# A change to a kernel

A Trainium2 kernel in raw Bass. Each change is traced through the code before it is run; then its result is given, and at the end why.

## The inputs

From the reference program:

~~~python
kernel_name = 'mk_decoder_preln_d4_seqx_r8_b6c9bd'
~~~

The reference program's inputs, by name, type and shape:

~~~text
x: float32 [16, 64, 256]
ctx_512: float32 [16, 64, 64]
L0_attn_Wq: float32 [192, 256]
L0_attn_Wk: float32 [192, 256]
L0_attn_Wv: float32 [384, 256]
L0_attn_Wb: float32 [6, 256]
L0_attn_Wa: float32 [6, 256]
L0_attn_A_log: float32 [6]
L0_attn_dt_bias: float32 [6]
L0_attn_conv_wq: float32 [192, 4]
L0_attn_conv_wk: float32 [192, 4]
L0_attn_conv_wv: float32 [384, 4]
L0_attn_Wg: float32 [384, 256]
L0_attn_norm_w: float32 [64]
L0_attn_Wo: float32 [256, 384]
L0_ffn_gate_w: float32 [256, 8]
L0_ffn_fc1_w: float32 [8, 256, 256]
L0_ffn_fc1_b: float32 [8, 256]
L0_ffn_fc2_w: float32 [8, 256, 256]
L0_ffn_fc2_b: float32 [8, 256]
L0_ffn_alpha: float32 [8]
L1_attn_Wa: float32 [64, 256]
L1_attn_ba: float32 [64]
L1_attn_Wb: float32 [64, 256]
L1_attn_bb: float32 [64]
L1_attn_Wout: float32 [256, 64]
L1_attn_bout: float32 [256]
L1_xattn_Wq: float32 [2048, 256]
L1_xattn_w_kc_q: float32 [16, 128, 192]
L1_xattn_w_kc_kv: float32 [16, 128, 64]
L1_xattn_W_qr: float32 [16, 192, 64]
L1_xattn_W_kr: float32 [16, 64, 64]
L1_xattn_Wo: float32 [256, 2048]
L1_ffn_Wg: float32 [8, 256, 256]
L1_ffn_Wu: float32 [8, 256, 256]
L1_ffn_Wd: float32 [8, 256, 256]
L1_ffn_Ga: float32 [2, 256, 64]
L1_ffn_Gb: float32 [2, 64, 256]
L1_ffn_Ua: float32 [2, 256, 64]
L1_ffn_Ub: float32 [2, 64, 256]
L1_ffn_Da: float32 [2, 256, 64]
L1_ffn_Db: float32 [2, 64, 256]
L1_ffn_Wr: float32 [256, 8]
L1_ffn_temperature: float32 [1]
L2_attn_Wq: float32 [16, 256, 16]
L2_attn_bq: float32 [16, 16]
L2_attn_Wk: float32 [16, 256, 16]
L2_attn_bk: float32 [16, 16]
L2_attn_Wv: float32 [16, 256, 16]
L2_attn_bv: float32 [16, 16]
L2_attn_Wo: float32 [256, 256]
L2_attn_bo: float32 [256]
L2_xattn_Wq: float32 [2048, 256]
L2_xattn_w_kc_q: float32 [16, 128, 192]
L2_xattn_w_kc_kv: float32 [16, 128, 64]
L2_xattn_W_qr: float32 [16, 192, 64]
L2_xattn_W_kr: float32 [16, 64, 64]
L2_xattn_Wo: float32 [256, 2048]
L2_ffn_weight: float32 [256, 256]
L2_ffn_scale: float32 [256]
L2_ffn_expert_masks: float32 [32, 256, 256]
L2_ffn_router_w: float32 [32, 256]
L3_attn_Wq_a: float32 [256, 192]
L3_attn_q_norm_w: float32 [192]
L3_attn_Wq_b: float32 [192, 3072]
L3_attn_Wk_rope: float32 [256, 64]
L3_attn_Wkv_a: float32 [256, 64]
L3_attn_kv_norm_w: float32 [64]
L3_attn_Wkv_b: float32 [64, 4096]
L3_attn_Wo: float32 [2048, 256]
L3_ffn_A: float32 [8, 64, 256]
L3_ffn_Bw: float32 [8, 256, 64]
L3_ffn_Wg: float32 [8, 256]
~~~

## The kernel

This version passes the check below. Parts that the changes do not touch are left out, as marked.

~~~python
from contextlib import ExitStack, contextmanager
import concourse.bass as bass
from concourse import mybir
P = 128
BATCH, SEQ, D = 16, 64, 256
TOK = BATCH * SEQ
NT = TOK // P
KC = D // P
BANK = 512
EPS_LN = 1e-5
ALU = mybir.AluOpType
ACT = mybir.ActivationFunctionType
AX = mybir.AxisListType
F32 = mybir.dt.float32
BF16 = mybir.dt.bfloat16
F32R = mybir.dt.float32r
U32 = mybir.dt.uint32
I32 = mybir.dt.int32
W_COLS = (16256, 2056, 8488, 16776, 15384, 2312, 14976, 16384, 16128, 2056, 2064)
STAGES = list(range(11))
class Region:
    def __init__(self, tensor, cols):
        self.tensor, self.cols, self.at = tensor, cols, 0
    def take(self, *dims, rows=P, dt=F32):
        n = 1
        for d in dims:
            n *= d
        words = (n + 1) // 2 if dt == BF16 else n
        assert self.at + words <= self.cols, (self.at, words, self.cols)
        ap = self.tensor[0:rows, self.at:self.at + words]
        self.at += words
        if dt not in (F32, F32R):
            ap = ap.bitcast(dt)
        if len(dims) > 1:
            names = "abcde"[:len(dims)]
            ap = ap.rearrange("p (" + " ".join(names) + ") -> p " + " ".join(names),
                              **{c: d for c, d in zip(names[1:], dims[1:])})
        return ap
    def clear(self):
        self.at = 0
class Named:
    pass
class Kit:
    @contextmanager
    def stage(self, *names):
        nc = self.nc
        self.serial += 1
        named = {n: nc.alloc_semaphore(f"{n}_{self.serial}") for n in names}
        if self.former:
            nc.clear_and_free_semaphores(self.former)
        self.former = list(named.values())
        with nc.Block() as block:
            yield block, named
class Chain:
    def __init__(self, eng, sem):
        self.eng, self.sem, self.n = eng, sem, 0
# ... lines 57 to 65 left out
def bc(ap, dim, n):
    lst = [list(p) for p in ap.ap]
    lst.insert(dim, [0, n])
    return bass.AP(tensor=ap.tensor, offset=ap.offset, ap=lst)
def beginning(k, scratch, load):
    nc = k.nc
    arrived = [f"x{i}" for i in range(NT // 2)]
    with k.stage("zeroed", "ident", "causal_in", "rev_in", "halves", *arrived, *NORM_SEMS) as (block, s):
# ... lines 74 to 130 left out
def norm_scale(k, s, act, i, grouped=False):
    nc = k.nc
    act.wait_ge(s["n_shift"], i + 1)
    for j in (2 * i, 2 * i + 1):
        to, of = k.h[:, j, :], k.x[:, j, :]
        if grouped:
            to = to.rearrange("p (g n d) -> p n g d", g=GQA_G, d=GQA_D)
            of = of.rearrange("p (n g d) -> p n g d", g=GQA_G, d=GQA_D)
        nc.scalar.activation(to, of, ACT.Identity, bias=k.nshift[:, j:j + 1],
# ... lines 140 to 165 left out
def load_L1_attn(k, w, sem):
    d, eng = k.dram, k.nc.sync
    w.wab = w.region.take(KC, P)
    w.wout = w.region.take(D, rows=64)
    w.bias = w.region.take(2, rows=64)
    w.bout = w.region.take(D)
    eng.dma_start(w.wab, d["L1_attn_WabT"].rearrange("(c p) s -> p c s", p=P)).then_inc(sem, 16)
    eng.dma_start(w.wout, d["L1_attn_WoutT"]).then_inc(sem, 16)
    eng.dma_start(w.bias, d["L1_attn_bab"]).then_inc(sem, 16)
    eng.dma_start(w.bout, row_on_all(d["L1_attn_bout"])).then_inc(sem, 16)
    return 64
def row_on_all(ap, n=P):
    return bass.AP(tensor=ap.tensor, offset=ap.offset, ap=[[0, n]] + [list(p) for p in ap.ap])
GQA_KV, GQA_G, GQA_D = 8, 4, 8
def load_gqa(k, w, sem):
    d, eng = k.dram, k.nc.sync
    w.keys = w.region.take(2, NT, SEQ)
    w.vt = w.region.take(BATCH, GQA_KV * GQA_D)
    w.gmask = w.region.take(2 * GQA_G)
    for half in range(2):
        for kv in range(4):
            rows = slice(64 * half + 8 * kv, 64 * half + 8 * kv + 8)
            for b in range(2):
                eng.dma_start(w.keys[rows, b, :, :].rearrange("p j t -> p (j t)"),
                              d["ctxK"][2 * b + kv % 2, :, 2 * half + kv // 2, :]).then_inc(sem, 16)
    for half in range(2):
        eng.dma_start(w.vt[64 * half:64 * half + 64, :, :], d["ctx_512"].rearrange("b t d -> t b d")).then_inc(sem, 16)
    eng.dma_start(w.gmask, d["const_gmask"]).then_inc(sem, 16)
    return 16 * (16 + 3)
def stage_gqa(k, w):
    nc, ps, x = k.nc, k.ps, k.x
    k.work.clear()
    mask = k.work.take(2, 4)
    kb = k.work.take(BATCH, 4, SEQ)
    qa = k.work.take(3, 2, GQA_G, SEQ)
    vb = k.work.take(BATCH, 4, 2, 16)
    pT = k.work.take(2, 4, GQA_G * SEQ)
    po = k.work.take(2, GQA_G, P)
    mx = k.work.take(2, 2, 16)
    rs = k.work.take(2, GQA_KV * GQA_G)
    o = k.work.take(2, D)
    scale = float(GQA_D) ** -0.5
    lows = (slice(32, 40), slice(96, 104))
    def out_bank():
        return ps[:, 7, :].rearrange("p (g n e) -> p g n e", n=GQA_KV, e=16)
    def lift(eng, copy, s, j, half):
        eng.wait_ge(s["topped"], j + 1)
        copy(qa[lows[half], j % 3, :, :, :].rearrange("p b g q -> p b (g q)"), bc(ps[lows[half], 6, 0:D], 1, 2)).then_inc(s["lifted"], 1)
    def pull(eng, copy, s, j):
        eng.wait_ge(s["pv"], 2 * j + 2)
        if j >= 2:
            eng.wait_ge(s["home"], j - 1)
        copy(po[:, j % 2, :, :].rearrange("p g (b q) -> p b g q", b=2),
             ps[:, 7, :].rearrange("p (b g q) -> p b g q", b=2, g=GQA_G)).then_inc(s["pulled"], 1)
    with k.stage("masked", "minus", "keyed", "vzero", "vones", "vals", "asked", "queried", "scored", "maxed", "topped", "lifted",
                 "crossed", "expd", "pv", "pulled", "home", "rsum", "normed", "added", *NORM_SEMS) as (block, s):
        @block.tensor
        def _(pe):
            def ask(j):
                if j:
                    pe.wait_ge(s["queried"], j)
                for g in range(GQA_G):
                    for half in range(2):
                        at = 64 * g + 32 * half
                        last = nc.tensor.matmul(ps[64 * half:64 * half + 32, 6, g * P:(g + 1) * P], k.h[:, j, at:at + 32],
                                                k.ident, start=True, stop=True, tile_position=(0, 64 * half))
                last.then_inc(s["asked"], 1)
            def scores(j, gp):
                pe.wait_ge(s["queried"], j + 1)
                pe.wait_ge(s["keyed"], j + 1)
                if 2 * j + gp:
                    pe.wait_ge(s["maxed"], 2 * j + gp)
                for b in range(2):
                    for half in range(2):
                        rows = slice(64 * half, 64 * half + 32)
                        last = nc.tensor.matmul(ps[:, half, b * D:(b + 1) * D],
                                                qa[rows, j % 3, b, 2 * gp:2 * gp + 2, :].rearrange("p g q -> p (g q)"),
                                                kb[rows, 2 * j + b, :, :].rearrange("p n t -> p (n t)"),
                                                start=True, stop=True, tile_position=(64 * half, 0))
                last.then_inc(s["scored"], 1)
            def tops(j):
                pe.wait_ge(s["maxed"], 2 * j + 2)
                pe.wait_ge(s["queried"], min(j + 2, NT))
                if j:
                    pe.wait_ge(s["lifted"], 2 * j)
                for gp in range(2):
                    for half in range(2):
                        last = nc.tensor.matmul(ps[lows[half], 6, gp * P:(gp + 1) * P], mx[:, j % 2, gp, 8 * half:8 * half + 8],
                                                k.ident, start=True, stop=True, tile_position=(0, 64 * half + 32))
                last.then_inc(s["topped"], 1)
            def cross(j, b):
                pe.wait_ge(s["lifted"], 2 * j + 2)
                if j:
                    pe.wait_ge(s["expd"], 2 * j - 1 + b)
                for pair in range(2):
                    for half in range(2):
                        rows = slice(64 * half, 64 * half + 40)
                        last = nc.tensor.matmul(ps[:, 2 + 2 * b + half, pair * D:(pair + 1) * D],
                                                kb[rows, 2 * j + b, 2 * pair:2 * pair + 2, :].rearrange("p n t -> p (n t)"),
                                                qa[rows, j % 3, b, :, :].rearrange("p g q -> p (g q)"),
                                                start=True, stop=True, tile_position=(64 * half, 0))
                last.then_inc(s["crossed"], 1)
            def weigh(j, b):
                pe.wait_ge(s["expd"], 2 * j + b + 1)
                if j == 0:
                    pe.wait_ge(s["vals"], 2)
                    pe.wait_ge(s["vones"], 2)
                elif b == 0:
                    pe.wait_ge(s["normed"], j)
                for m in range(4):
                    last = nc.tensor.matmul(ps[32 * m:32 * m + 32, 7, b * D:(b + 1) * D],
                                            vb[:, 2 * j + b, m, :, :].rearrange("p n e -> p (n e)"), pT[:, b, m, :],
                                            start=True, stop=True, tile_position=(0, 32 * m))
                last.then_inc(s["pv"], 1)
            def bring(j):
                pe.wait_ge(s["pulled"], j + 1)
                for g in range(GQA_G):
# ... lines 283 to 285 left out
            hold(k, 2, 8)
            for t in range(NT + 2):
                if t < NT:
                    scores(t, 0)
                if t == 0:
                    hold(k, 4, 6)
# ... lines 292 to 301 left out
                if t == 0:
                    hold(k, 4, 3)
                if 1 <= t <= NT:
                    weigh(t - 1, 0)
                if t < NT:
                    tops(t)
                if 1 <= t <= NT:
                    weigh(t - 1, 1)
            for i in range(NT // 2):
                norm_turn(k, s, pe, i, (0, 1))
        @block.gpsimd
        def _(pool):
            def spread(j):
                nc.gpsimd.tensor_tensor(kb[:, 2 * j:2 * j + 2, :, :], bc(w.keys[:, :, j, :], 2, 4), bc(mask, 3, SEQ),
                                        ALU.mult).then_inc(s["keyed"], 1)
            nc.gpsimd.memset(w.keys[96:128, :, :, :], -1.0).then_inc(s["minus"], 1)
            pool.wait_ge(w.sem, w.loaded)
            pool.wait_ge(s["minus"], 2)
            pool.wait_ge(s["masked"], 3)
            spread(0)
            nc.gpsimd.memset(vb, 0.0).then_inc(s["vzero"], 1)
            spread(1)
            pool.wait_ge(s["vzero"], 1)
            pool.wait_ge(s["keyed"], 2)
            for g in range(2):
                nc.gpsimd.memset(vb[64 * g:64 * g + 64, :, :, g, 8:9], 1.0).then_inc(s["vones"], 1)
            pool.wait_ge(s["vones"], 2)
            for j in range(2, NT):
                spread(j)
        @block.scalar
        def _(act):
            def query(j):
                act.wait_ge(s["asked"], j + 1)
                if j >= 3:
                    act.wait_ge(s["crossed"], 2 * j - 4)
                nc.scalar.copy(qa[0:96, j % 3, :, :, :].rearrange("p b g q -> p g b q"),
                               ps[0:96, 6, :].rearrange("p (g b q) -> p g b q", g=GQA_G, b=2)).then_inc(s["queried"], 1)
            def exps(j, b):
                act.wait_ge(s["crossed"], 2 * j + b + 1)
                if j:
                    act.wait_ge(s["pv"], 2 * j - 1 + b)
                nc.scalar.activation(pT[:, b, :, :].rearrange("p m q -> p (m q)"),
                                     ps[:, 2 + 2 * b:4 + 2 * b, :].rearrange("p a q -> p (a q)"), ACT.Exp,
                                     scale=scale).then_inc(s["expd"], 1)
            query(0)
            for t in range(NT + 1):
                if t:
                    exps(t - 1, 0)
# ... lines 350 to 355 left out
                if t == 0:
                    act.wait_ge(w.sem, w.loaded)
                    act.wait_ge(s["vzero"], 1)
                    for g in range(2):
                        r = slice(64 * g, 64 * g + 64)
                        nc.scalar.copy(vb[r, :, :, g, 0:8], w.vt[r, :, :].rearrange("p b (m n d) -> p b m n d", n=2, d=8)[:, :, :, g, :]).then_inc(s["vals"], 1)
# ... lines 362 to 372 left out
        def _(dve):
            def top(j, gp):
                dve.wait_ge(s["scored"], 2 * j + gp + 1)
                if j >= 2:
                    dve.wait_ge(s["topped"], j - 1)
                nc.vector.tensor_reduce(mx[:, j % 2, gp, :], ps[:, 0:2, :].rearrange("p a (n t) -> p (a n) t", t=SEQ), AX.X,
                                        ALU.max).then_inc(s["maxed"], 1)
            def finish(j):
# ... lines 381 to 383 left out
                nc.vector.tensor_tensor(o[:, j % 2, :].rearrange("p (n g d) -> p g n d", g=GQA_G, d=GQA_D), out_bank()[:, :, :, 0:8],
                                        bc(rs[:, j % 2, :].rearrange("p (g n) -> p g n", n=GQA_KV), 3, 8), ALU.mult).then_inc(s["normed"], 1)
                dve.wait_ge(s["normed"], j + 1)
                nc.vector.tensor_tensor(x[:, j, :], x[:, j, :], o[:, j % 2, :], ALU.add).then_inc(s["added"], 1)
            def front(i):
                dve.wait_ge(s["added"], 2 * i + 2)
                norm_front(k, s, dve, i)
            nc.vector.memset(w.keys[32:64, :, :, :], -1.0).then_inc(s["minus"], 1)
            dve.wait_ge(w.sem, w.loaded)
            nc.vector.tensor_tensor(mask, bc(w.gmask[:, 0:4], 1, 2), bc(w.gmask[:, 4:8], 1, 2), ALU.add).then_inc(s["masked"], 1)
            dve.wait_ge(s["masked"], 1)
            for rows in (slice(32, 64), slice(96, 128)):
                nc.vector.tensor_copy(mask[rows, :, :].rearrange("p b n -> p (b n)"), k.ident[rows, rows.start:rows.start + 8]).then_inc(s["masked"], 1)
            for t in range(NT + 2):
                if t < NT:
                    top(t, 0)
                if t >= 2:
                    finish(t - 2)
                if t == NT:
                    pull(dve, nc.vector.tensor_copy, s, NT - 1)
                if t < NT:
                    top(t, 1)
# ... lines 406 to 412 left out
NH, DH = 16, 64
# ... lines 414 to 417 left out
        rows, u, cols = key
# ... lines 419 to 434 left out
CORE_SEMS = ("narrowed", "q_proj", "q_ready", "scored", "maxed", "centred", "expd", "summed", "recip", "probs", "turned",
             "copied", "pv", "ctx", "out", "added", *NORM_SEMS)
def attend(k, block, s, t, key_rows, q_of, q_hooks, scale, causal=None, turn_banks=(2, 3), turned=True, lag=2):
    nc, ps, x = k.nc, k.ps, k.x
    @block.tensor
    def _(pe):
        def scores(h):
# ... lines 442 to 448 left out
            for b in range(BATCH):
                tok, at = b * SEQ, (b // 2) * SEQ
                last = nc.tensor.matmul(ps[64 * (b % 2):64 * (b % 2) + 64, 4 + hh, at:at + SEQ],
                                        q_of(h)[:, tok:tok + SEQ], t.kk[r0:r1, tok:tok + SEQ],
                                        start=causal is None, stop=True, skip_group_check=causal is not None,
                                        tile_position=(r0, 64 * (b % 2)))
            last.then_inc(s["scored"], 1)
# ... lines 456 to 500 left out
        else:
            hold(k, 6, 10)
# ... lines 503 to 537 left out
    def _(dve):
# ... lines 539 to 547 left out
        for h in range(NH + lag):
# ... lines 549 to 557 left out
            dve.wait_ge(s["scored"], g + 1)
            nc.vector.tensor_reduce(mx, sc, AX.X, ALU.max).then_inc(s["maxed"], 1)
            dve.wait_ge(s["maxed"], g + 1)
# ... lines 561 to 575 left out
def load_latent_cross(k, w, sem, L):
    d, eng = k.dram, k.nc.sync
    r = w.region
# ... lines 579 to 594 left out
        of = d["const_rope192"]
# ... lines 596 to 604 left out
        rows = slice(64 * hh, 64 * hh + 64)
# ... lines 606 to 614 left out
def fold_cross(k, w, t, c1, qf):
    nc, ps = k.nc, k.ps
# ... lines 617 to 619 left out
    with k.stage("czero", "vzero", "vals", "c1", "c1s", "pm", "pms", "qf", "qfs", "rope", "dup", "kkT", "kks") as (block, s):
        @block.tensor
        def _(pe):
            pe.wait_ge(w.sem, w.loaded)
            def first_products(g):
                if g >= 2:
                    pe.wait_ge(s["c1s"], g - 1)
                for p in range(2):
                    for tile, apart, at_row, width, first in ((0, 64, 0, 64, 0), (1, 64, 0, 64, 96), (2, 32, 0, 32, 64), (2, 32, 64, 32, 160)):
                        at = (3 * p + tile) * DH
                        for e in range(2):
                            r, to = slice(64 * e, 64 * e + 64), at_row + apart * e
                            last = nc.tensor.matmul(ps[to:to + width, 5 * (g % 2) + e, at:at + DH], w.qr[r, 2 * g + p, first:first + width],
                                                    w.kr[r, 2 * g + p, :], start=True, stop=True, tile_position=(64 * e, to))
                last.then_inc(s["c1"], 1)
            def output_products(g):
                if g:
                    pe.wait_ge(s["pms"], g)
                for i in range(4):
                    h = 4 * g + i
                    last = nc.tensor.matmul(ps[64 * (h % 2):64 * (h % 2) + 64, 2, (i // 2) * D:(i // 2 + 1) * D],
                                            w.kckv[:, h, :], w.wo[:, h, :], start=True, stop=True,
                                            tile_position=(0, 64 * (h % 2)))
# ... lines 643 to 664 left out
        def _(pool):
            nc.gpsimd.memset(c1, 0.0).then_inc(s["czero"], 1)
            nc.gpsimd.memset(t.kvt, 0.0).then_inc(s["vzero"], 1)
# ... lines 668 to 683 left out
        def _(dve):
# ... lines 685 to 695 left out
            dve.wait_ge(s["vzero"], 1)
            for jj in range(2):
                rows = slice(64 * jj, 64 * jj + 64)
                nc.vector.tensor_copy(t.kvt[rows, :, jj, :], w.raw[rows, :, :]).then_inc(s["vals"], 1)
# ... lines 700 to 708 left out
            for jp in range(4):
                at = (jp % 2) * 256
                nc.vector.tensor_copy(kkv[:, jp], ps[:, 6 + jp // 2, at:at + 256].rearrange("p (b j t) -> p b j t", b=2, j=2)).then_inc(s["kks"], 1)
def stage_L1_both(k, w):
    nc, ps = k.nc, k.ps
# ... lines 714 to 724 left out
    S = 64
    turned_in = (6, 7)
    with k.stage("proj", "tanh", "cut", "scan", "out", "hb", "xh", "xs", "vzero", "vals", "c1", "c1s", "c2", "c2s", "nf", "nfs",
                 "pm", "pms", "rope", "kkT", "kks", *NORM_SEMS) as (block, s):
        @block.tensor
        def _(pe):
# ... lines 731 to 736 left out
            def turned_keys():
                pe.wait_ge(s["rope"], 4)
                for n in range(8):
                    for half in range(2):
                        last = nc.tensor.matmul(ps[64 * half:64 * half + 64, 6 + n // 4, (n % 4) * P:(n % 4 + 1) * P],
                                                w.raw[:, n, :], k.ident, start=True, stop=True, tile_position=(0, 64 * half))
                last.then_inc(s["kkT"], 1)
            def first_products(g):
                if g:
                    pe.wait_ge(s["c1s"], g)
                for half in range(2):
                    for i in range(4):
                        h = 4 * g + i
                        r = slice(64 * (h % 2), 64 * (h % 2) + 64)
                        at = (2 * half + i // 2) * DH
                        last = nc.tensor.matmul(ps[0:96, h % 2, at:at + DH], w.qr[r, h // 2, half * 96:(half + 1) * 96],
                                                w.kr[r, h // 2, :], start=True, stop=True, tile_position=(64 * (h % 2), 0))
# ... lines 754 to 772 left out
            def output_products(g):
                if g:
                    pe.wait_ge(s["pms"], g)
                for i in range(4):
                    h = 4 * g + i
                    last = nc.tensor.matmul(ps[64 * (h % 2):64 * (h % 2) + 64, 2, (i // 2) * D:(i // 2 + 1) * D],
                                            w.kckv[:, h, :], w.wo[:, h, :], start=True, stop=True,
                                            tile_position=(0, 64 * (h % 2)))
# ... lines 781 to 787 left out
            hold(k, 4, 10)
# ... lines 789 to 863 left out
        def _(pool):
            nc.gpsimd.memset(kvt, 0.0).then_inc(s["vzero"], 1)
# ... lines 866 to 870 left out
        def _(dve):
# ... lines 872 to 886 left out
            dve.wait_ge(s["vzero"], 1)
            for jj in range(2):
                rows = slice(64 * jj, 64 * jj + 64)
                nc.vector.tensor_copy(kvt[rows, :, jj, :], w.raw[rows, :, :]).then_inc(s["vals"], 1)
# ... lines 891 to 897 left out
            for jp in range(4):
                at = (jp % 2) * 256
                nc.vector.tensor_copy(kkv[:, jp], ps[:, 6 + jp // 2, at:at + 256].rearrange("p (b j t) -> p b j t", b=2, j=2)).then_inc(s["kks"], 1)
# ... lines 901 to 914 left out
    w.region.clear()
    t = Latent(w.region, w.region, kk, kvt, pm, w.region)
    qb = w.region.take(2, TOK)
    with k.stage(*CORE_SEMS) as (block, s):
# ... lines 919 to 926 left out
        def act_q(act, h):
            u, half = divmod(h, 2)
            act.wait_ge(s["q_proj"], h + 1)
            if u >= 2:
                act.wait_ge(s["scored"], 2 * u - 2)
# ... lines 932 to 938 left out
    nc, ps = k.nc, k.ps
# ... lines 940 to 951 left out
        more = Region(room.enter_context(nc.sbuf_tensor("cross_2", [P, cols], F32, side="left")), cols)
        rounded = Region(room.enter_context(nc.sbuf_tensor("rounded_6", [P, rounded_cols], F32R, side="left")), rounded_cols)
        attend_L2(k, w, qf, pm, kvt, c1, kk, more, rounded)
def attend_L2(k, w, qf, pm, kvt, c1, kk, more, rounded):
    nc, ps = k.nc, k.ps
    t = Named()
    t.kk, t.kvt, t.pm = kk, kvt, pm
    own = qf.rearrange("p u c a q -> p (u c a q)").rearrange("p (u n) -> p u n", n=TOK)
# ... lines 960 to 975 left out
    with k.stage("h_top", "h_rest", "w_top", "w_rest", "cosed", "sined", "roped", *CORE_SEMS) as (block, s):
# ... lines 977 to 1037 left out
        def copy_q(act, v):
            u, part = divmod(v, 4)
            act.wait_ge(s["narrowed"], v + 1)
            if u >= 2:
                act.wait_ge(s["scored"], 2 * u - 2)
# ... lines 1043 to 1070 left out
def load_L3_attn(k, w, sem):
    d, eng, r = k.dram, k.nc.sync, w.region
# ... lines 1073 to 1075 left out
    w.mark = r.at
# ... lines 1077 to 1094 left out
    of = d["const_rope64T"]
    eng.dma_start(w.ropeT[:, 0, :], of[:, 0, :]).then_inc(sem, 16)
    for n in range(4):
        rows = slice(32, 64) if n < 2 else slice(0, 32)
        eng.dma_start(w.ropeT[32 * n:32 * n + 32, 1, :], of[rows, 1, :]).then_inc(sem, 16)
    of = d[p + "q_norm_w"]
# ... lines 1101 to 1106 left out
def stage_L3_attn(k, w):
    nc, ps = k.nc, k.ps
# ... lines 1109 to 1123 left out
    with k.stage("sorted", "lat", "sq", "mean", "std", "rstd", "qn", "dup", "kvn", "kra", "krb", "vzero", "t_qn", "t_km", "c_qn", "c_km",
# ... lines 1125 to 1136 left out
        def values(eng, copy, jj):
            rows = slice(64 * jj, 64 * jj + 64)
            eng.wait_ge(s["t_kv"], 1)
            eng.wait_ge(s["vzero"], 1)
            copy(kvt[rows, :, jj, :], ps[rows, 3, :].rearrange("p (n d) -> p n d", d=DH)).then_inc(s["kvs"], 1)
        @block.tensor
        def _(pe):
# ... lines 1144 to 1160 left out
            hold(k, 7, 10)
# ... lines 1162 to 1166 left out
        def _(pool):
            pool.wait_ge(w.sem, w.loaded)
            for made, loaded in ((rot, w.rot), (w.low[0:64], w.rot_low)):
                to = made.rearrange("p u (n e q) -> p u n e q", n=2, e=2)
                of = loaded.rearrange("p (u e) (n q) -> p u e n q", e=2, n=2)
                for e in range(2):
                    for n in range(2):
                        nc.gpsimd.tensor_copy(to[:, :, n, e, :], of[:, :, e, n, :]).then_inc(s["sorted"], 1)
            nc.gpsimd.memset(kvt, 0.0).then_inc(s["vzero"], 1)
        @block.scalar
        def _(act):
# ... lines 1178 to 1202 left out
            copied(act, lambda to, of, by: nc.scalar.activation(to, of, ACT.Copy, scale=by), nc.scalar.copy, 0)
# ... lines 1204 to 1207 left out
        def _(dve):
# ... lines 1209 to 1227 left out
            copied(dve, lambda to, of, by: nc.vector.tensor_scalar(to, of, by, None, ALU.mult), nc.vector.tensor_copy, 1)
            values(dve, nc.vector.tensor_copy, 1)
    w.region.at = w.mark
    t = Latent(w.region, w.region, kk, kvt, w.pm, Region(k.h.rearrange("p j d -> p (j d)"), NT * D))
    cs = w.region.take(2, BANK)
    by_seq = lambda ap: ap.rearrange("p (b t) -> p b t", t=SEQ)
    with k.stage("r_proj", "n_proj", "q_top", "cosed", "sined", *CORE_SEMS) as (block, s):
        def place(v):
            return v // 2, slice((v % 2) * BANK, (v % 2 + 1) * BANK)
        def projected(pe, v):
# ... lines 1238 to 1244 left out
            for to, made in ((0, "r_proj"), (1, "n_proj")):
                rows = slice(64 * to, 64 * to + 64)
                nc.tensor.matmul(ps[:, (2 * (v % 2), 1)[to], :], w.low[rows, u, :], qnT[rows, 1, tok], start=False, stop=True,
                                 tile_position=(64 * to, 0)).then_inc(s[made], 1)
        def act_q(act, v):
            u, tok = place(v)
            act.wait_ge(s["n_proj"], v + 1)
            if u >= 2:
                act.wait_ge(s["scored"], 2 * u - 2)
            for e in range(2):
                nc.scalar.copy(qb[0:64, 2 * (u % 2) + e, tok], ps[64 * e:64 * e + 64, 1, :]).then_inc(s["q_top"], 1)
        def dve_q(dve, v):
# ... lines 1257 to 1260 left out
            for to, of in ((slice(0, 64), slice(64, 128)), (slice(64, 128), slice(0, 64))):
                nc.vector.tensor_tensor(by_seq(sn[to, v % 2, :]), by_seq(ps[of, 2 * (v % 2), :]), bc(w.ropeT[of, 1, :], 1, 8),
# ... lines 1263 to 1282 left out
def pick_first(k, chain, vals, f, sel, picked=None):
    nc = k.nc
    E = vals.shape[-1]
    chain.step(nc.vector.tensor_reduce(f.mx, vals, AX.X, ALU.max))
    chain.step(nc.vector.tensor_tensor(f.eq, vals, bc(f.mx, 2, E), ALU.is_equal))
# ... lines 1288 to 1310 left out
def hold(k, bank, n):
    for _ in range(n):
        k.nc.tensor.matmul(k.ps[:, bank, :], k.ident16, k.causal, start=True, stop=True)
def load_L0_ffn(k, w, sem):
    d, eng, r = k.dram, k.nc.sync, w.region
# ... lines 1316 to 1326 left out
def stage_L0_ffn(k, w):
    nc, ps, x, E = k.nc, k.ps, k.x, 8
# ... lines 1329 to 1340 left out
    with k.stage("h_top", "h_rest", "w_top", "w_rest", "logits", "shifted", "exps", "chain", "comb", "combT", "cT", "h1", "gelu", "a_top", "a_rest", "d_top", "d_rest", "y", "acc", "bias", "biased",
# ... lines 1342 to 1481 left out
def load_L1_ffn(k, w, sem):
    d, eng, r = k.dram, k.nc.sync, w.region
# ... lines 1484 to 1496 left out
def stage_L1_ffn(k, w):
    import math
    nc, ps, x, E = k.nc, k.ps, k.x, 8
# ... lines 1500 to 1513 left out
    with k.stage("h_top", "h_rest", "w_top", "w_rest", "low", "lowed", "logits", "z", "sig", "dist", "expd", "chain", "gu", "silu", "mid", "a_top", "a_rest", "d_top", "d_rest", "y", "acc",
# ... lines 1515 to 1685 left out
def load_L2_ffn(k, w, sem):
    d, eng, r = k.dram, k.nc.sync, w.region
    w.mask = r.take(32, KC, D)
# ... lines 1689 to 1693 left out
    for e in range(32):
        eng.dma_start(w.mask[:, e], d[p + "masksT"][e].rearrange("(c p) o -> p c o", p=P)).then_inc(sem, 16)
# ... lines 1696 to 1699 left out
def stage_L2_ffn(k, w):
    nc, ps, x, h, E = k.nc, k.ps, k.x, k.h, 32
# ... lines 1702 to 1710 left out
    before, every = r.take(P, dt=BF16), r.take(P, dt=BF16)
    number = r.take(BLOCKS)
    place = r.take(NT, E)
    count, nblk, ends, base, one = (r.take(E) for _ in range(5))
# ... lines 1715 to 1720 left out
    flat = w.mask.rearrange("p e c o -> p (e c o)")
    by_group = lambda t: t.rearrange("(g n p) d -> g p n d", n=GROUP, p=P)
    sorted_in, sorted_out = by_group(k.sorted_in), by_group(k.sorted_out)
    with k.stage("logits", "shifted", "exps", "chain", "ternary", "masked", "order", "sel", "ranks", "spots", "table",
# ... lines 1725 to 1729 left out
        def _(pe):
# ... lines 1731 to 1739 left out
            def apply(b):
                pe.wait_ge(s["sortedT"], b + 1)
                pe.wait_ge(s["masked"], 2 * b + 2)
                if b >= 4:
                    pe.wait_ge(s["ys"], b - 3)
                for c in range(KC):
                    for half in range(2):
                        own = slice(ROWS * half, ROWS * half + ROWS)
                        last = nc.tensor.matmul(ps[own, 4 + b % 4, 0:D], sortedT[:, b % TURNED, c, own],
                                                weight[:, (2 * b + half) % WEIGHTS, c, :],
                                                start=c == 0, stop=c == KC - 1, tile_position=(0, ROWS * half))
                last.then_inc(s["y"], 1)
            def fold_nope(g):
                if g >= 2:
                    pe.wait_ge(s["noped"], g - 1)
                for a, (first, to) in enumerate(((0, 0), (P, 64))):
                    for i in range(4):
                        last = nc.tensor.matmul(ps[to:P, 2 + g % 2, (a * 4 + i) * DH:(a * 4 + i + 1) * DH],
                                                k.next.qnT[:, 4 * g + i, first:first + P - to], k.next.kT[:, 4 * g + i, :],
                                                start=True, stop=True, tile_position=(0, to))
                last.then_inc(s["nope"], 1)
            def fold_out(g):
                if g >= 2:
                    pe.wait_ge(s["pms"], g - 1)
                for i in range(4):
                    at = 4 * g + i
                    last = nc.tensor.matmul(ps[64 * (at % 2):64 * (at % 2) + 64, g % 2, (i // 2) * D:(i // 2 + 1) * D],
                                            k.next.vT[:, at, :], k.next.wo[:, at, :], start=True, stop=True,
                                            tile_position=(0, 64 * (at % 2)))
# ... lines 1769 to 1779 left out
            hold(k, 4, 36)
            pe.wait_ge(k.next.sem, k.next.loaded)
            for g in range(4):
                fold_nope(g)
                fold_out(g)
            pe.wait_ge(s["noped"], 4)
            pe.wait_ge(s["pms"], 4)
            turn(0)
            turn(1)
            for b in range(TILES):
                if b + 2 < TILES:
                    turn(b + 2)
                apply(b)
            for i in range(NT // 2):
                norm_turn(k, s, pe, i, (0, 1))
        @block.scalar
        def _(act):
            act.wait_ge(s["shifted"], 1)
            nc.scalar.activation(pr, pr, ACT.Exp).then_inc(s["exps"], 1)
            def copy_turned(b):
                act.wait_ge(s["sorted"], b + 1)
                if b >= TURNED:
                    act.wait_ge(s["y"], b - TURNED + 1)
                nc.scalar.copy(sortedT[:, b % TURNED].rearrange("p c t -> p (c t)"), ps[:, b % 4, 0:KC * P]).then_inc(s["sortedT"], 1)
            for g in range(4):
                act.wait_ge(s["nope"], g + 1)
# ... lines 1806 to 1856 left out
        def _(dve):
# ... lines 1858 to 1860 left out
            for at in range(0, BLOCKS, 32):
                n = min(32, BLOCKS - at)
                chain.step(nc.vector.tensor_scalar(number[:, at:at + n], k.rev[:, 0:n], -1.0, 32.0 + at, ALU.mult, ALU.add))
# ... lines 1864 to 1890 left out
            for b in range(BLOCKS):
                at = nc.vector.value_load(table[0:1, b:b + 1], min_val=0, max_val=(E - 1) * KC * D)
                if b >= WEIGHTS:
                    dve.wait_ge(s["y"], (b - WEIGHTS) // 2 + 1)
                nc.vector.tensor_tensor(weight[:, b % WEIGHTS].rearrange("p c o -> p (c o)"), flat[:, bass.ds(at, KC * D)],
                                        w.wT.rearrange("p c o -> p (c o)"), ALU.mult).then_inc(s["masked"], 1)
# ... lines 1897 to 1906 left out
def load_L3_ffn(k, w, sem):
    d, eng, r = k.dram, k.nc.sync, w.region
# ... lines 1909 to 1914 left out
def stage_L3_ffn(k, w):
    nc, ps, x, E, R = k.nc, k.ps, k.x, 8, 64
# ... lines 1917 to 1923 left out
    with k.stage("logits", "shifted", "exps", "chain", "low", "kept", "turned", "copied", "y", "added") as (block, s):
# ... lines 1925 to 1978 left out
def load_L2_attn(k, w, sem):
    d, eng, r = k.dram, k.nc.sync, w.region
# ... lines 1981 to 1990 left out
def stage_L2_attn(k, w):
    nc, ps, x = k.nc, k.ps, k.x
# ... lines 1993 to 2001 left out
    with k.stage("bk", "qk", "queries", "keys", "xb", "v", "vzero", "vals", "scored", "maxed", "centred", "expd", "summed", "recip", "probs", "turned", "copied", "pv",
# ... lines 2003 to 2009 left out
        def _(pe):
# ... lines 2011 to 2018 left out
            for b in range(BATCH):
                if b % 8 == 0:
                    pe.wait_ge(s["queries"], b // 8 + 1)
                for g in range(2):
                    for c in range(KC):
                        last = nc.tensor.matmul(ps[64 * g:64 * g + 64, b // 4, (b % 4) * P:(b % 4 + 1) * P],
                                                k.hT[:, c, b * SEQ:(b + 1) * SEQ], w.v[:, c, g * P:(g + 1) * P],
                                                start=c == 0, stop=c == KC - 1, tile_position=(0, 64 * g))
                if b % 4 == 3:
                    last.then_inc(s["v"], 1)
            def scores(u):
                c, i = divmod(u, 4)
                at = 6 * (u % 2)
                if u == 0:
                    pe.wait_ge(s["vals"], 4)
# ... lines 2034 to 2037 left out
                for bank in range(2):
                    nc.tensor.matmul(ps[:, at + bank, :], k.ident16, k.causal, start=True, stop=False, skip_group_check=True)
                for b in range(BATCH):
                    j = b // 2
                    last = nc.tensor.matmul(ps[64 * (b % 2):64 * (b % 2) + 64, at + j // 4, (j % 4) * P:(j % 4 + 1) * P],
                                            qT[rows, c, b * SEQ:(b + 1) * SEQ], kexp[rows, c, :, b * SEQ:(b + 1) * SEQ],
                                            start=False, stop=True, skip_group_check=True, tile_position=(32 * i, 64 * (b % 2)))
                last.then_inc(s["scored"], 1)
# ... lines 2046 to 2053 left out
            def weigh(u):
# ... lines 2055 to 2058 left out
                for b in range(BATCH):
                    last = nc.tensor.matmul(ps[32 * i:32 * i + 32, 4 + b // 8, (b % 8) * SEQ:(b % 8 + 1) * SEQ],
                                            vblk[:, b, u, :, :].rearrange("p g d -> p (g d)"),
                                            pT[:, u % 2, b // 2, 64 * (b % 2):64 * (b % 2) + 64], start=True, stop=True,
                                            tile_position=(0, 32 * i))
# ... lines 2064 to 2083 left out
        def _(pool):
            nc.gpsimd.memset(vblk, 0.0).then_inc(s["vzero"], 1)
# ... lines 2086 to 2119 left out
        def _(dve):
# ... lines 2121 to 2127 left out
            dve.wait_ge(s["vzero"], 1)
            for n in range(4):
# ... lines 2130 to 2134 left out
                ins.then_inc(s["vals"], 1)
            def centre(u):
                sc = ps[:, 6 * (u % 2):6 * (u % 2) + 2, :].rearrange("p a (h t) -> p (a h) t", t=SEQ)
                dve.wait_ge(s["scored"], u + 1)
                nc.vector.tensor_reduce(mx[:, u % 2, :], sc, AX.X, ALU.max).then_inc(s["maxed"], 1)
                dve.wait_ge(s["maxed"], u + 1)
# ... lines 2141 to 2168 left out
def load_L0_attn(k, w, sem):
    d, eng, r = k.dram, k.nc.sync, w.region
# ... lines 2171 to 2175 left out
    w.rows = r.take(2, NH0)
# ... lines 2177 to 2192 left out
        for half in range(2):
# ... lines 2194 to 2199 left out
def stage_L0_attn(k, w):
    nc, ps, x = k.nc, k.ps, k.x
    k.work.clear()
    r = w.region
# ... lines 2204 to 2207 left out
    mark = k.work.at, r.at
# ... lines 2209 to 2215 left out
    with k.stage("proj", "conv", "silu", "gate", "gated", "ba", "bac", "z", "az", "e", "ln", "ea", "g", "sq", "wn") as (block, s):
        @block.tensor
        def _(pe):
# ... lines 2219 to 2243 left out
            hold(k, 2, 12)
# ... lines 2245 to 2313 left out
    with k.stage("ss", "logs", "rinv", "unit", "vT", "vc") as (block, s):
# ... lines 2315 to 2353 left out
    k.work.at, r.at = mark
# ... lines 2355 to 2375 left out
    with k.stage(*names) as (block, s):
# ... lines 2377 to 2385 left out
        def _(pe):
            def decays(h):
# ... lines 2388 to 2390 left out
                for half, own in enumerate(halves):
                    last = nc.tensor.matmul(ps[own, front_banks(h)[0], :], w.tri[own, 0, :], flat(gm[h % 2])[own, :],
                                            start=True, stop=True, tile_position=(SEQ * half, SEQ * half))
                last.then_inc(s["X"], 1)
            def products(h, q, bank):
                n, rows = h // 3, slice(32 * (h % 3), 32 * (h % 3) + 32)
                for j in range(NT):
                    for half, own in enumerate(halves):
                        last = nc.tensor.matmul(ps[own, bank, j * SEQ:(j + 1) * SEQ], qk[rows, 2 + n, tokens(j, half)],
                                                qk[rows, q + n, tokens(j, half)], start=True, stop=True,
                                                tile_position=(32 * (h % 3), SEQ * half))
# ... lines 2402 to 2409 left out
            def turn(h):
                pe.wait_ge(s["R1"], h + 1)
                for j in range(NT):
                    for half, own in enumerate(halves):
                        last = nc.tensor.matmul(ps[own, front_banks(h)[1], j * SEQ:(j + 1) * SEQ], Rm[h % 4][own, j, :],
                                                k.ident[own, own], start=True, stop=True, tile_position=(SEQ * half, SEQ * half))
                last.then_inc(s["turned"], 1)
            def first(h, l):
# ... lines 2418 to 2423 left out
                for j in range(NT):
                    for half, own in enumerate(halves):
                        last = nc.tensor.matmul(ps[own, 3 * (h % 2), j * SEQ:(j + 1) * SEQ], Fl[h % 2][l][own, j, :],
                                                Tm[h % 4][own, j, :], start=True, stop=True, tile_position=(SEQ * half, SEQ * half))
                last.then_inc(s["W"], 1)
            def second(h, l):
# ... lines 2430 to 2434 left out
                if l < 5:
                    for j in range(NT):
                        for half, own in enumerate(halves):
                            nc.tensor.matmul(ps[own, 3 * (h % 2) + 1, j * SEQ:(j + 1) * SEQ], Rm[h % 4][own, j, :],
                                             Wm[h % 2][own, j, :], start=True, stop=True, tile_position=(SEQ * half, SEQ * half))
                for j in range(NT):
                    for half, own in enumerate(halves):
                        last = nc.tensor.matmul(ps[own, 3 * (h % 2) + 2, j * SEQ:(j + 1) * SEQ], Wm[h % 2][own, j, :],
                                                Rm[h % 4][own, j, :], start=True, stop=True, tile_position=(SEQ * half, SEQ * half))
                last.then_inc(s["XX"], 1)
            def solve(h):
                pe.wait_ge(s["R"], nth(h, 5, 5))
                for j in range(NT):
                    for half, own in enumerate(halves):
                        last = nc.tensor.matmul(ps[own, 3 * (h % 2), j * DV0:(j + 1) * DV0], Rm[h % 4][own, j, :],
                                                vt[own, j, h * DV0:(h + 1) * DV0], start=True, stop=True,
                                                tile_position=(SEQ * half, SEQ * half))
                last.then_inc(s["U"], 1)
            def outputs(h):
                pe.wait_ge(s["Us"], h + 1)
                for j in range(NT):
                    for half, own in enumerate(halves):
                        last = nc.tensor.matmul(ps[own, 3 * (h % 2) + 1, j * DV0:(j + 1) * DV0], A[h % 4][own, j, :],
                                                Um[h % 2][own, j, :], start=True, stop=True, tile_position=(SEQ * half, SEQ * half))
# ... lines 2459 to 2634 left out
                    nc.vector.tensor_tensor(o, o, bc(ss[:, rows, 2 * pair:2 * pair + 2], 3, DV0), ALU.mult).then_inc(s["on"], 1)
# ... lines 2636 to 2698 left out
    own = slice(2 * P, 3 * P)
# ... lines 2700 to 2716 left out
                nc.vector.tensor_tensor(heads, heads, bc(ss[:, pairs(i), 4:6], 3, DV0), ALU.mult).then_inc(s["on"], 1)
# ... lines 2718 to 2762 left out
        k.ps = ctx.enter_context(nc.psum_tensor("ps", [P, 8, BANK], F32))
# ... lines 2764 to 2860 left out
    same = a // SEQ == b // SEQ
# ... lines 2862 to 2899 left out
~~~

## The check

Each version is built for the chip and then run in the instruction-level simulator with its race detector on. The run must end, and the outputs must be finite and agree with the reference within bounds. A version can fail by a data race, a semaphore race, a deadlock, NaN or inf, wrong values, a read of memory that it has not written, or a refusal by the build. The simulator fills memory that was never written with NaN and refuses most reads of bytes that still belong to an earlier tile.

## Change 1, to the kernel above

~~~diff
--- before.py
+++ after.py
@@ -16,7 +16,7 @@
 F32R = mybir.dt.float32r
 U32 = mybir.dt.uint32
 I32 = mybir.dt.int32
-W_COLS = (16256, 2056, 8488, 16776, 15384, 2312, 14976, 16384, 16128, 2056, 2064)
+W_COLS = (16256, 2568, 8488, 16776, 15384, 2312, 14976, 16384, 16128, 2568, 2064)
 STAGES = list(range(11))
 class Region:
     def __init__(self, tensor, cols):
@@ -182,20 +182,27 @@
     w.keys = w.region.take(2, NT, SEQ)
     w.vt = w.region.take(BATCH, GQA_KV * GQA_D)
     w.gmask = w.region.take(2 * GQA_G)
+    w.near = w.region.take(NT, SEQ)
     for half in range(2):
         for kv in range(4):
             rows = slice(64 * half + 8 * kv, 64 * half + 8 * kv + 8)
             for b in range(2):
                 eng.dma_start(w.keys[rows, b, :, :].rearrange("p j t -> p (j t)"),
                               d["ctxK"][2 * b + kv % 2, :, 2 * half + kv // 2, :]).then_inc(sem, 16)
+                at = 64 * half + 32 * b + 8 * kv
+                eng.dma_start(w.near[at:at + 8, :, :].rearrange("p j t -> p (j t)"),
+                              d["ctxK"][2 * b + kv % 2, :, 2 * half + kv // 2, :]).then_inc(sem, 16)
     for half in range(2):
         eng.dma_start(w.vt[64 * half:64 * half + 64, :, :], d["ctx_512"].rearrange("b t d -> t b d")).then_inc(sem, 16)
     eng.dma_start(w.gmask, d["const_gmask"]).then_inc(sem, 16)
-    return 16 * (16 + 3)
+    return 16 * (32 + 3)
 def stage_gqa(k, w):
     nc, ps, x = k.nc, k.ps, k.x
     k.work.clear()
     mask = k.work.take(2, 4)
+    wide = k.work.take(4)
+    qs = k.work.take(3, GQA_G, SEQ)
+    ks = k.work.take(NT, 4, SEQ)
     kb = k.work.take(BATCH, 4, SEQ)
     qa = k.work.take(3, 2, GQA_G, SEQ)
     vb = k.work.take(BATCH, 4, 2, 16)
@@ -206,6 +213,7 @@
     o = k.work.take(2, D)
     scale = float(GQA_D) ** -0.5
     lows = (slice(32, 40), slice(96, 104))
+    second = (slice(32, 64), slice(96, 128))
     def out_bank():
         return ps[:, 7, :].rearrange("p (g n e) -> p g n e", n=GQA_KV, e=16)
     def lift(eng, copy, s, j, half):
@@ -217,13 +225,14 @@
             eng.wait_ge(s["home"], j - 1)
         copy(po[:, j % 2, :, :].rearrange("p g (b q) -> p b g q", b=2),
              ps[:, 7, :].rearrange("p (b g q) -> p b g q", b=2, g=GQA_G)).then_inc(s["pulled"], 1)
-    with k.stage("masked", "minus", "keyed", "vzero", "vones", "vals", "asked", "queried", "scored", "maxed", "topped", "lifted",
+    with k.stage("masked", "minus", "widened", "near", "moved", "keyed", "vzero", "vones", "vals", "asked", "queried", "scored", "maxed", "topped", "lifted",
                  "crossed", "expd", "pv", "pulled", "home", "rsum", "normed", "added", *NORM_SEMS) as (block, s):
         @block.tensor
         def _(pe):
             def ask(j):
                 if j:
                     pe.wait_ge(s["queried"], j)
+                    pe.wait_ge(s["moved"], 2 * j)
                 for g in range(GQA_G):
                     for half in range(2):
                         at = 64 * g + 32 * half
@@ -232,20 +241,23 @@
                 last.then_inc(s["asked"], 1)
             def scores(j, gp):
                 pe.wait_ge(s["queried"], j + 1)
-                pe.wait_ge(s["keyed"], j + 1)
+                pe.wait_ge(s["moved"], 2 * j + 2)
+                pe.wait_ge(s["near"], j + 1)
                 if 2 * j + gp:
                     pe.wait_ge(s["maxed"], 2 * j + gp)
                 for b in range(2):
                     for half in range(2):
-                        rows = slice(64 * half, 64 * half + 32)
-                        last = nc.tensor.matmul(ps[:, half, b * D:(b + 1) * D],
-                                                qa[rows, j % 3, b, 2 * gp:2 * gp + 2, :].rearrange("p g q -> p (g q)"),
-                                                kb[rows, 2 * j + b, :, :].rearrange("p n t -> p (n t)"),
-                                                start=True, stop=True, tile_position=(64 * half, 0))
+                        at = 64 * half + 32 * b
+                        rows = slice(at, at + 32)
+                        asked = qs[rows, j % 3, 2 * gp:2 * gp + 2, :] if b else qa[rows, j % 3, 0, 2 * gp:2 * gp + 2, :]
+                        last = nc.tensor.matmul(ps[:, half, b * D:(b + 1) * D], asked.rearrange("p g q -> p (g q)"),
+                                                ks[rows, j, :, :].rearrange("p n t -> p (n t)"),
+                                                start=True, stop=True, tile_position=(at, 0))
                 last.then_inc(s["scored"], 1)
             def tops(j):
                 pe.wait_ge(s["maxed"], 2 * j + 2)
                 pe.wait_ge(s["queried"], min(j + 2, NT))
+                pe.wait_ge(s["moved"], 2 * min(j + 2, NT))
                 if j:
                     pe.wait_ge(s["lifted"], 2 * j)
                 for gp in range(2):
@@ -255,6 +267,7 @@
                 last.then_inc(s["topped"], 1)
             def cross(j, b):
                 pe.wait_ge(s["lifted"], 2 * j + 2)
+                pe.wait_ge(s["keyed"], j + 1)
                 if j:
                     pe.wait_ge(s["expd"], 2 * j - 1 + b)
                 for pair in range(2):
@@ -311,15 +324,20 @@
                 norm_turn(k, s, pe, i, (0, 1))
         @block.gpsimd
         def _(pool):
+            def spread_near(j):
+                nc.gpsimd.tensor_tensor(ks[:, j, :, :], bc(w.near[:, j, :], 1, 4), bc(wide, 2, SEQ), ALU.mult).then_inc(s["near"], 1)
             def spread(j):
                 nc.gpsimd.tensor_tensor(kb[:, 2 * j:2 * j + 2, :, :], bc(w.keys[:, :, j, :], 2, 4), bc(mask, 3, SEQ),
                                         ALU.mult).then_inc(s["keyed"], 1)
             nc.gpsimd.memset(w.keys[96:128, :, :, :], -1.0).then_inc(s["minus"], 1)
             pool.wait_ge(w.sem, w.loaded)
             pool.wait_ge(s["minus"], 2)
+            pool.wait_ge(s["widened"], 4)
+            spread_near(0)
             pool.wait_ge(s["masked"], 3)
             spread(0)
             nc.gpsimd.memset(vb, 0.0).then_inc(s["vzero"], 1)
+            spread_near(1)
             spread(1)
             pool.wait_ge(s["vzero"], 1)
             pool.wait_ge(s["keyed"], 2)
@@ -327,6 +345,7 @@
                 nc.gpsimd.memset(vb[64 * g:64 * g + 64, :, :, g, 8:9], 1.0).then_inc(s["vones"], 1)
             pool.wait_ge(s["vones"], 2)
             for j in range(2, NT):
+                spread_near(j)
                 spread(j)
         @block.scalar
         def _(act):
@@ -336,6 +355,9 @@
                     act.wait_ge(s["crossed"], 2 * j - 4)
                 nc.scalar.copy(qa[0:96, j % 3, :, :, :].rearrange("p b g q -> p g b q"),
                                ps[0:96, 6, :].rearrange("p (g b q) -> p g b q", g=GQA_G, b=2)).then_inc(s["queried"], 1)
+                for half in range(2):
+                    nc.scalar.copy(qs[second[half], j % 3, :, :],
+                                   ps[64 * half:64 * half + 32, 6, :].rearrange("p (g b q) -> p g b q", g=GQA_G, b=2)[:, :, 1, :]).then_inc(s["moved"], 1)
             def exps(j, b):
                 act.wait_ge(s["crossed"], 2 * j + b + 1)
                 if j:
@@ -392,6 +414,10 @@
             dve.wait_ge(w.sem, w.loaded)
             nc.vector.tensor_tensor(mask, bc(w.gmask[:, 0:4], 1, 2), bc(w.gmask[:, 4:8], 1, 2), ALU.add).then_inc(s["masked"], 1)
             dve.wait_ge(s["masked"], 1)
+            for half in range(2):
+                own = slice(64 * half, 64 * half + 32)
+                for to in (own, second[half]):
+                    nc.vector.tensor_copy(wide[to, :], mask[own, 0, :]).then_inc(s["widened"], 1)
             for rows in (slice(32, 64), slice(96, 128)):
                 nc.vector.tensor_copy(mask[rows, :, :].rearrange("p b n -> p (b n)"), k.ident[rows, rows.start:rows.start + 8]).then_inc(s["masked"], 1)
             for t in range(NT + 2):
~~~

### Trace

1. The hunks, in order.
- `W_COLS` entries 1 and 9 go from 2056 to 2568.
- `load_gqa` takes `w.near` (8 x 64 words), adds 16 DMAs and returns `16 * (32 + 3)`.
- `stage_gqa` takes `wide` (4), `qs` (3 x 4 x 64) and `ks` (8 x 4 x 64) from `k.work`, and names `second`.
- The stage gains semaphores `widened`, `near` and `moved`.
- `ask` gains a wait on `moved`.
- `scores` waits on `moved` and `near` in place of `keyed`; it reads 32-row operands at four row positions, still into banks 0 and 1.
- `tops` waits on `moved`, and `cross` waits on `keyed`.
- Pool gains `spread_near`. ACT's `query` gains two copies from bank 6 into `qs`. DVE gains four copies from `mask` to `wide`.

2. Load space and count. `GQA_KV` is 8, so `w.vt` is 16 x 64 = 1024 words. The old sum is 1024 + 1024 + 8 = 2056, and `near` adds 512, which gives 2568 exactly. The key DMAs number 2 x 4 x 2 = 16; each now has a `near` partner, giving 32, plus two for `vt` and one for `gmask`. That is 35 increments of 16, as returned. Consumers wait for the full count.

3. Work space. The old takes sum to 8 + 4096 + 1536 + 2048 + 2048 + 1024 + 64 + 64 + 512 = 11400 words. The new ones add 4 + 768 + 2048 = 2820, for 14220. The size of `k.work` and the total SBUF allocation are in lines left out, so no limit can be set against it.

4. Is every row of `near` written with the right keys? `at = 64 * half + 32 * b + 8 * kv` gives 0, 8, 16, 24 for half 0, b 0; 32 to 56 for b 1; then 64 to 88 and 96 to 120. Each is 8 rows, so all 128 are covered. Row `64*half + 32*b + 8*kv` holds what `keys[64*half + 8*kv, b]` holds, so the source index agrees with the old layout.

5. `wide`. DVE forms `mask` on all rows, waits `masked >= 1`, then copies `mask[0:32, 0]` to `wide[0:32]` and `wide[32:64]`, and likewise from 64:96 to 64:96 and 96:128. The later copies into `mask` touch only 32:64 and 96:128, so they cannot spoil these reads. The two b planes of `mask` are equal, so using plane 0 is right. The four increments match `pool.wait_ge(s["widened"], 4)`.

6. `ks`. `bc(w.near[:, j, :], 1, 4)` is [128, 4, 64] and `bc(wide, 2, SEQ)` is [128, 4, 64]; the output is the same. Both inputs are in SBUF, which GpSimd may read. Pool issues `spread_near(0)`, `spread_near(1)`, then j = 2 to 7, eight increments in j order. `scores(j, ...)` waits `near >= j + 1`, so j = 0 needs 1 and j = 7 needs 8. Each j writes its own slice, so no slot is reused.

7. `kb` is no longer read by `scores`; `cross` reads it and now has `pe.wait_ge(s["keyed"], j + 1)`. At j = 0 it needs 1, at j = 7 it needs 8, and `spread` yields eight. No other printed PE reader of `kb` remains. Pool's wait for `keyed >= 2` still follows `spread(0)` and `spread(1)`.

8. `qs`. The PSUM source view is [32, 4, 64] after `[:, :, 1, :]`, and the destination `qs[second[half], j % 3]` is [32, 4, 64]. Source starts are 0 and 64, destination starts 32 and 96. ACT reads PSUM and writes fp32 to SBUF, which is legal. The copies sit after `wait_ge(s["asked"], j + 1)`. For reuse, j = 3 writes slot 0 after `crossed >= 2`, meaning both `cross(0, ...)` have completed. Could `scores(0, ...)` still be reading? It feeds `maxed`, which feeds `tops` and `lifted`, on which `cross(0)` waits, so it is finished. At j = 7, `crossed >= 10` covers `cross(4, 1)`, the last reader chain of slot 1.

9. Bank 6. `ask(j)` overwrites quadrants 0 and 2 after `moved >= 2j`, which includes both copies of `query(j - 1)`. `tops(j)` writes rows 32:40 and 96:104 after `moved >= 2 * min(j + 2, 8)`: 4 at j = 0, 10 at j = 3, 16 at j = 7. ACT produces two per query, 16 in all, so no wait exceeds supply. The added waits trail `queried` by two ACT copies that need nothing further, so they make no new cycle. The placement of some `ask`, `query` and `cross` calls is left out.

10. Now the new matmuls in `scores`. For j = 0, gp = 0 the issue order is:
- b 0, half 0: rows 0:32, `ps[:, 0, 0:256]`, tile (0, 0)
- b 0, half 1: rows 64:96, `ps[:, 1, 0:256]`, tile (64, 0)
- b 1, half 0: rows 32:64, `ps[:, 0, 256:512]`, tile (32, 0)
- b 1, half 1: rows 96:128, `ps[:, 1, 256:512]`, tile (96, 0)

M is 2 x 64 = 128, so each output spans all four quadrants; N is 256. The operand rows agree: `qa` plane 0 with `ks` for b 0, `qs` with `ks` for b 1, both starting at `at`. The values would be right.

11. Do two different row tiles now share a bank? Tile rows 0 and 32 both write bank 0, and 64 and 96 both write bank 1. In the code before, rows 0:32 wrote only bank 0 and rows 64:96 only bank 1; b 0 and b 1 of a half shared a row tile, so those two were serial in the array. The Trainium skill's page PSUM — Partial Sum Buffer says different row tiles cannot access one bank at the same time, that software must synchronise them, and that such writes, from row tiles of one tiling mode, into one bank and quadrant raise the collision error even at other columns.

12. Does anything separate them? The page TensorE: Matmul & The Clock Gate says matmuls on distinct row groups run concurrently, starting about 4 ns apart, though they start and finish in program order. A matmul of 256 columns streams for 256 / 2.4 = about 107 ns warm, more when cold. One matmul (row 64, bank 1) lies between the tiles at rows 0 and 32, and it is itself on another row group. So the third may start well before the first has drained. There is no wait between the four: the only increment is `last.then_inc(s["scored"], 1)` after all of them. Ordered completion does not keep the streams from overlapping. Disjoint columns 0:256 and 256:512 do not help either, since the conflict is per bank and quadrant.

13. Every trip repeats this: j = 3, gp = 1 and j = 7, gp = 1 use the same four tiles and two banks. The printed neighbours are unlike it: `cross` gives each row tile its own bank through `2 + 2 * b + half`, and `first_products` uses bank `h % 2` with row `64 * (h % 2)`.

14. Weighing. Counts, shapes, slot reuse and values all hold, and no deadlock appears in the printed lines. Space in `k.work` stays unproved. The one fault traced is unordered TensorE writes from row tiles 0 and 32 into bank 0, and from 64 and 96 into bank 1, met at the first `scores(0, 0)`. The forecast is a PSUM bank conflict reported as a data race; the remaining doubt is how strictly the detector treats row tiles on one queue.

Verdict before the run: it fails with a data race (chance of passing: 21 in 100).

### Result

The version failed with a data race.

~~~text
PsumBankConflict: PSUM bank conflict (core 0): PE WRITE(ps) and the earlier PE WRITE(ps) both use PSUM bank 0, partitions 0-31, and nothing orders them: the earlier instruction is PE instruction #2031 and engine PE is only synchronized with PE instructions through #2022. PSUM collision: two Tensor Engine matmuls from different row tiles (stationary operands at SBUF partitions 0 and 32, tiling mode 32x128) write the same PSUM bank quadrant (partitions 0-127 and 0-127) without ordering. The PE array runs different row tiles of one tiling mode concurrently; on trn2 this is NRT error 1004 (PSUM_COLLISION) at 4 or more fp32 columns per matmul and silently wrong sums at 1-2 columns.
Prior Instruction I-3303 :  PE Matmult wait:S[near_6]>=1 out=[dt.float32@ps_set:[[4096, 128], [1, 256]]] in=[dt.float32@work_1_set+780:[[33888, 32], [1, 256]], dt.float32@work_1_set+6924:[[33888, 32], [1, 128]]] start_tensor_calc=True stop_tensor_calc=True tile_size=(32, 128) tile_position=(0, 0) 
Current Instruction I-3305 :  PE Matmult out=[dt.float32@ps_set+256:[[4096, 128], [1, 256]]] in=[dt.float32@work_1_set+1085196:[[33888, 32], [1, 256]], dt.float32@work_1_set+1084428:[[33888, 32], [1, 128]]] start_tensor_calc=True stop_tensor_calc=True tile_size=(32, 128) tile_position=(32, 0) 
~~~

## Trying a fix

Steps 11 and 12 found this fault. In the message, PE instruction #2031, at tile_position=(0, 0), and the current one, at (32, 0), both write bank 0, at columns 0 and 256. The PE is synchronized only through #2022. Rows 64 and 96 clash alike in bank 1. A completion wait between the b pairs supplies the order.

~~~diff
--- before.py
+++ after.py
@@ -226,5 +226,5 @@
         copy(po[:, j % 2, :, :].rearrange("p g (b q) -> p b g q", b=2),
              ps[:, 7, :].rearrange("p (b g q) -> p b g q", b=2, g=GQA_G)).then_inc(s["pulled"], 1)
-    with k.stage("masked", "minus", "widened", "near", "moved", "keyed", "vzero", "vones", "vals", "asked", "queried", "scored", "maxed", "topped", "lifted",
+    with k.stage("masked", "minus", "widened", "near", "moved", "keyed", "vzero", "vones", "vals", "asked", "queried", "paired", "scored", "maxed", "topped", "lifted",
                  "crossed", "expd", "pv", "pulled", "home", "rsum", "normed", "added", *NORM_SEMS) as (block, s):
         @block.tensor
@@ -254,4 +254,7 @@
                                                 ks[rows, j, :, :].rearrange("p n t -> p (n t)"),
                                                 start=True, stop=True, tile_position=(at, 0))
+                    if b == 0:
+                        last.then_inc(s["paired"], 1)
+                        pe.wait_ge(s["paired"], 2 * j + gp + 1)
                 last.then_inc(s["scored"], 1)
             def tops(j):
~~~

The b 0 matmuls at rows 0 and 64 complete before those at rows 32 and 96 start; within each pair the banks differ. Matmuls complete in order, so one increment covers a pair. Each call adds one to paired, and the wait 2 * j + gp + 1 runs from 1 to 16, so no deadlock follows. The message shows work rows of 33888 words, above the 14220 taken. One more semaphore and a hidden later fault are the remaining risks. Chance of passing: 88 in 100.

The patched version passed the check.

The run confirms that ordering the b 0 pair before the b 1 pair clears the conflict in both banks; the patched version was not run on a chip. It cures the fault and keeps `near`, `qs` and `ks`. It gives up the overlap of the two pairs, so at most two row tiles run together. The one wait also orders row 32 after row 64 and row 96 after row 0, which share no bank.

## Why change 1 failed

The rule is in the Trainium skill's page PSUM — Partial Sum Buffer: different row tiles of one tiling mode run concurrently and must not write one bank and quadrant unordered, even at disjoint columns. Before the change each bank that `scores` writes had one row tile there, so its two matmuls were serial.

A chip would be harmed: the page measured error 1004 at 4 or more columns per matmul, and these have 256 (this kernel on a chip: not run).

The trace in hindsight. The forecast was right. Steps 10 to 12 decided it.

The first result settles step 14's doubt about the detector: it does object to row tiles on one PE queue. It also closes step 3's doubt on `k.work`: the build succeeded, and the printed row pitch exceeds the 14220 words taken.

Steps 3 and 9 openly left the `k.work` size and some call placements to omitted lines; the finding did not rest on them. The patched version passed, so the added waits and the values, which steps 4 to 9 held to be sound, hid no second fault that the check can find.

To carry over. When a change moves matmul operands to other SBUF start partitions, list each matmul's row tile beside its PSUM bank and quadrants.
